# A change to a kernel

A Trainium2 kernel in raw Bass. Each change is traced through the code before it is run; then its result is given, and at the end why.

## The inputs

From the reference program:

~~~python
kernel_name = 'mk_gnn_preln_d2_gnn_r16_1deaf7'
~~~

The reference program's inputs, by name, type and shape:

~~~text
x: float32 [6250, 256]
src: int32 [100000]
dst: int32 [100000]
L0_gnn_Wp1: float32 [256, 256]
L0_gnn_bp1: float32 [256]
L0_gnn_Wm1: float32 [256, 512]
L0_gnn_bm1: float32 [256]
L0_gnn_Wm2: float32 [256, 512]
L0_gnn_bm2: float32 [256]
L0_gnn_Wm3: float32 [256, 512]
L0_gnn_bm3: float32 [256]
L0_gnn_ln2_g: float32 [256]
L0_gnn_ln2_b: float32 [256]
L0_gnn_ln3_g: float32 [256]
L0_gnn_ln3_b: float32 [256]
L1_gnn_Wq: float32 [256, 256]
L1_gnn_bq: float32 [256]
L1_gnn_Wk: float32 [256, 256]
L1_gnn_bk: float32 [256]
L1_gnn_Wv: float32 [256, 256]
L1_gnn_bv: float32 [256]
L1_gnn_Wo: float32 [256, 256]
L1_gnn_bo: float32 [256]
~~~

## The kernel

This version passes the check below. Parts that the changes do not touch are left out, as marked.

~~~python
from contextlib import ExitStack
import concourse.bass as bass
from concourse import mybir
F32, BF16, I32, I16 = mybir.dt.float32, mybir.dt.bfloat16, mybir.dt.int32, mybir.dt.int16
ALU, ACT, AX = mybir.AluOpType, mybir.ActivationFunctionType, mybir.AxisListType
P = 128
D = 256
KC = D // P
HEADS = 8
HD = D // HEADS
EPS = 1e-5
NEG = -1e30
FAR = 1_000_000.0
ACC = D + HEADS
KV = 2 * D
STATE = ACC + HEADS
SLOT = 4
# ... lines 18 to 23 stand in the diff
LEVELS = COLS + P.bit_length() - 1
NODES = 8192
class Count:
    def __init__(self, sem, start=0):
        self.sem, self.base = sem, start
    def of(self, i, u, per=UN):
        return self.base + (i * per + (u + 1))
    def close(self, n):
        self.base += n
class Chain:
    def __init__(self, eng, sem):
        self.eng, self.sem, self.base = eng, sem, 0
    def inc(self, ins):
        ins.then_inc(self.sem, 1)
        self.base += 1
        return self.base
    def link(self, ins):
        self.eng.wait_ge(self.sem, self.inc(ins))
def staged(eng, steps, un, stages):
    stages = [(delay, stage, rest[0] if rest else steps) for delay, stage, *rest in stages]
    turns = -(-max(delay + count for delay, _, count in stages) // un)
    def turn(i, active):
        for u in range(un):
            started = []
            for delay, stage, count in stages:
# ... lines 49 to 51 left out
                parts = stage(i + d, uu)
# ... lines 53 to 58 left out
def gnn_kernel(nc, x, src, dst, wp1, bp1, wm1, bm1, wm2, bm2, wm3, bm3, g2, b2, g3, b3,
               wq, bq, wk, bk, wv, bv, wo, bo, out):
    N, E = x.shape[0], src.shape[0]
# ... lines 62 to 64 left out
    NB = -(-(-(-E // P)) // J)
    NB = -(-NB // UB) * UB
    CH = NB * J
    LASTE = E - (P - 1) * CH
    EMPTY = P * CH
    PAD = NT * P - 1
    RP = -(-(-(-(E + (SLOT - 1) * N) // SLOT)) // P)
    NBA = -(-(-(-RP // R)) // UB) * UB
    RP = NBA * R
    SL = RP * SLOT
    NOROW = P * RP
    assert 0 < TAIL < P and 0 < LASTE < CH and PAD >= N
    tab = nc.dram_tensor("tab", [NT * P, D], F32, kind="Internal").ap()
    hist = nc.dram_tensor("hist", [EMPTY + 1, D], F32, kind="Internal").ap()
# ... lines 79 to 90 left out
        return bass.AP(tensor=v.tensor, offset=v.offset, ap=[[0, n], [1, v.shape[0]]])
    with ExitStack() as top:
# ... lines 93 to 95 left out
        def sb(stack, name, shape, dt=F32):
            names[name] = names.get(name, 0) + 1
            return stack.enter_context(nc.sbuf_tensor(f"{name}_{names[name]}", shape, dt))
        def sem(name):
            return top.enter_context(nc.semaphore(name))
        X = sb(top, "X", [P, NT, D])
        src_ix = sb(top, "src_ix", [P, CH + 2 * J], I32)
        dst_ix = sb(top, "dst_ix", [P, max(CH + 2 * J, SL + UB * R * SLOT)], I32)
        reset = sb(top, "reset", [P, CH])
        row_reset = sb(top, "row_reset", [P, RP])
        row_node = sb(top, "row_node", [P, RP + UB * R], I32)
# ... lines 107 to 116 stand in the diff
        stat = sb(top, "stat", [P, UN, 6])
        mv = sb(top, "mv", [P, UN, 2])
        sd = sb(top, "sd", [P, UN])
        rstd = sb(top, "rstd", [P, NT])
        nmr = sb(top, "nmr", [P, NT])
        rows_upto = sb(top, "rows_upto", [P, NT])
        rows_own = sb(top, "rows_own", [P, NT])
        trio = top.enter_context(nc.psum_tensor("trio", [P, 3 * 512], F32))
        wide = top.enter_context(nc.psum_tensor("wide", [P, 3 * 512], F32))
        tail = top.enter_context(nc.psum_tensor("tail", [P, 2 * 512], F32))
        bank = [t[:, n * 512:(n + 1) * 512] for t in (trio, wide) for n in range(3)] + [tail[:, n * 512:(n + 1) * 512] for n in range(2)]
        bank = bank[0:3] + [bank[6]] + bank[3:6] + [bank[7]]
# ... lines 129 to 131 left out
        s_misc = Count(sem("s_misc"))
# ... lines 133 to 144 left out
        c_eix, c_batch, c_w, c_e = (Count(sem(n)) for n in ("c_eix", "c_batch", "c_w", "c_e"))
        s_held = {"vector": sem("s_held_v"), "pool": sem("s_held_p")}
        s_pe = Count(sem("s_pe"))
        s_dve = Count(sem("s_dve"))
        chain = Chain(nc.vector, sem("chain"))
# ... lines 150 to 166 left out
        ones = sb(top, "ones", [P, P])
        keys_of = {w: nc.dram_tensor(f"keys{w}", [P * w + 2], I32, kind="Internal").ap() for w in (CH, RP)}
        with scope() as st0:
            zrow = sb(st0, "zrow", [1, D + STATE])
            pad2 = sb(st0, "pad2", [1, 2], I32)
            with block() as blk:
                @blk.gpsimd
                def _(g):
                    g.memset(ident[:, :], 0.0).then_inc(s_const, 1)
                    g.memset(ones[:, :], 1.0).then_inc(s_const, 1)
                    g.memset(src_ix[:, :], PAD).then_inc(s_const, 1)
                    g.memset(row_node[:, :], PAD).then_inc(s_const, 1)
                    g.memset(dst_ix[:, :], PAD).then_inc(s_const, 1)
# ... lines 180 to 188 left out
                def _(sp):
                    for c in counts:
                        sp.sem_inc(c.sem, UN)
                    sp.dma_start(X[:, 0:NT - 1, :], x[0:(NT - 1) * P, :].rearrange("(t p) f -> p t f", p=P)).then_inc(s_load, 16)
                    sp.wait_ge(s_const, 11)
                    full = (P - 1) * CH
                    for dest, v in ((src_ix, src), (dst_ix, dst)):
                        sp.dma_start(dest[0:P - 1, 0:CH], v[0:full].rearrange("(p j) -> p j", j=CH)).then_inc(s_load, 16)
                        sp.dma_start(dest[P - 1:P, 0:LASTE], v[full:E].rearrange("(p j) -> p j", p=1)).then_inc(s_load, 16)
                    sp.dma_start(X[0:TAIL, NT - 1, :], x[(NT - 1) * P:N, :]).then_inc(s_load, 16)
                    sp.dma_start(hist[EMPTY:EMPTY + 1, :], zrow[:, 0:D]).then_inc(s_load, 16)
                    sp.dma_start(ahist[NOROW:NOROW + 1, :], zrow[:, D:D + STATE]).then_inc(s_load, 16)
                    for w, keys in keys_of.items():
                        sp.dma_start(keys[0:1].rearrange("(a b) -> a b", a=1), pad2[:, 0:1]).then_inc(s_load, 16)
                        sp.dma_start(keys[P * w + 1:P * w + 2].rearrange("(a b) -> a b", a=1), pad2[:, 1:2]).then_inc(s_load, 16)
# ... lines 204 to 222 stand in the diff
                g.iota(self.jpi[:, :], [[1, self.chains], [self.chains, self.CH // self.chains]], base=0, channel_multiplier=0).then_inc(s_const, 1)
                g.iota(self.first_i[:, :], [[0, 1]], base=0, channel_multiplier=self.CH).then_inc(s_const, 1)
            def sync(self, sp):
                CH, keys = self.CH, keys_of[self.CH]
                sp.dma_start(keys[1:P * CH + 1].rearrange("(p j) -> p j", j=CH), self.order[:, 0:CH]).then_inc(s_misc2.sem, 16)
                sp.wait_ge(s_misc2.sem, s_misc2.base + 16)
# ... lines 229 to 237 stand in the diff
                chain.inc(v.tensor_copy(self.firstf[:, :], self.first_i[:, :]))
                v.wait_ge(s_misc2.sem, s_misc2.base + 32)
                chain.link(v.tensor_copy(nearf[:, :], self.near[:, :]))
                chain.link(v.tensor_tensor(neq[:, :], nearf[:, 0:CH + 1], nearf[:, 1:CH + 2], ALU.not_equal))
                chain.inc(v.tensor_scalar(self.reset[:, :], neq[:, 0:CH], NEG, None, ALU.mult))
                chain.link(v.tensor_scalar(jp[:, :], jp[:, :], FAR, None, ALU.add))
# ... lines 244 to 268 stand in the diff
                at = chain.inc(v.bn_stats(stat[:, u, :], of_y(i, u)))
                yield
                hold(v, "vector", chain.sem, at)
                v.bn_aggr(mv[:, u, :], stat[:, u, :]).then_inc(c_stat.sem, 1)
            def recip(i, u):
                v.wait_ge(c_sd.sem, c_sd.of(i, u))
                tile = bass.ds(i * UN + u, 1)
                at = chain.inc(v.reciprocal(rstd[:, tile], sd[:, u:u + 1]))
                yield
                v.wait_ge(chain.sem, at)
# ... lines 279 to 284 left out
        def project(weights, emit, stores, store_sp, per_out, now, later, begin=None, shuffle=None):
            loaded = s_misc2.base + 16 * len(now)
            with scope() as st, block() as blk:
                h, hT = ring(st, "h"), ring(st, "hT")
                @blk.vector
                def _(v):
# ... lines 291 to 300 left out
                    stages = [(0, stats), (2, recip), (7, finish)]
                    if shuffle:
                        def first(i, u):
                            v.wait_ge(s_misc2.sem, loaded)
                            shuffle(v)
                            v.sem_inc(s_dve.sem, 1)
# ... lines 307 to 322 left out
                def _(pe):
# ... lines 324 to 337 left out
                    if shuffle:
                        pe.wait_ge(s_dve.sem, s_dve.base + 1)
# ... lines 340 to 361 left out
        def max_pass(G, side, tiles, marks=None):
            with block() as blk:
                @blk.gpsimd
                def _(g):
                    if marks:
                        marks.pool(g)
                    side.start_pool(g)
                    def gather(i, b):
                        g.wait_ge(c_eix.sem, c_eix.of(i, b, UB))
                        g.wait_ge(s_hs[b].sem, s_hs[b].base + i * 16)
                        for k in range(J):
                            g.indirect_dma_start(G[b][:, k, :], None, tab, bass.IndirectOffsetOnAxis(ix[:, b, k:k + 1], 0)).then_inc(s_eg[b].sem, 16)
# ... lines 374 to 412 stand in the diff
                    if marks:
                        marks.sync(sp)
                    side.sync(sp)
                    def store(i, b):
                        sp.wait_ge(c_batch.sem, c_batch.of(i, b, UB))
                        sp.dma_start(hist_p[:, bass.ds((i * UB + b) * J, J), :], G[b][:, :, :]).then_inc(s_hs[b].sem, 16)
                    staged(sp, NB, UB, tiles.sync(sp) + [(0, store)])
                    for b in range(UB):
# ... lines 421 to 434 stand in the diff
                s_hs[b].close(NB // UB * 16)
            if marks:
                marks.close()
            side.close()
            tiles.close()
        class LayerInput:
            def __init__(self, st, w, bias, from_x, to_x=None):
                self.w, self.bias, self.from_x, self.to_x = w, bias, from_x, to_x
                self.h, self.hT = sb(st, "h", [P, UB, D]), sb(st, "hT", [P, D])
                self.turned, self.product = bank[7][:, 0:D], bank[7][:, D:2 * D]
# ... lines 445 to 451 left out
            def scalar(self, a):
                def relu(i, b):
                    a.wait_ge(c_T.sem, c_T.of(i - 1, b, UB))
                    a.activation(self.h[:, b, :], X[:, i * UB + b, :], ACT.Relu, bias=nmr[:, bass.ds(i * UB + b, 1)],
                                 scale=rstd[:, bass.ds(i * UB + b, 1)]).then_inc(c_h.sem, 1)
                def evac(i, b):
                    a.wait_ge(c_T.sem, c_T.of(i, b, UB))
                    a.activation(self.hT[:, :], self.turned, ACT.Copy).then_inc(c_hT.sem, 1)
                return [(0, relu, NT)] if self.from_x else [], (0, evac, NT)
            def sync(self, sp):
                def load(i, b):
                    sp.wait_ge(c_T.sem, c_T.of(i - 1, b, UB))
                    sp.dma_start(self.h[:, b, :], tab_t[bass.ds(i * UB + b, 1), :, :].rearrange("a p f -> p (a f)")).then_inc(s_tile[b].sem, 16)
# ... lines 465 to 481 left out
            def close(self):
                for c in (c_T, c_hT, c_mm, c_keep):
                    c.close(NT)
                if self.from_x:
                    c_h.close(NT)
                else:
                    for b in range(UB):
                        s_tile[b].close(len(range(b, NT, UB)) * 16)
        def is_first(i, b, k=0, first=1):
            return isinstance(i, int) and i * UB + b < first and k == 0
        def times(i, b, per, k=None):
            return i * (UB * per) + (b * per + (per if k is None else k))
        class Sort:
            def __init__(self, st):
# ... lines 496 to 499 left out
                self.perm = sb(st, "perm", [P, 2 * (LEVELS - COLS) - 1, P])
# ... lines 501 to 503 left out
                self.before = sb(st, "before", [NT, P])
# ... lines 505 to 507 left out
                for k in range(1, LEVELS + 1):
                    for j in range(k - COLS - 1, -1, -1):
                        self.plan.append(("cross", k, j, q, made, swaps))
                        q, made, swaps = 1 - q, made + 1, swaps + 1
# ... lines 512 to 514 left out
                    for s in range(min(k, COLS) - 1, -1, -1):
# ... lines 516 to 518 left out
                        if after is None:
                            q, made = 0, made + 2
# ... lines 521 to 532 left out
            def step(self, v, n, slot, second):
# ... lines 534 to 625 left out
                def stage(i, b):
                    e = self.entry(i * UB + b, second)
                    if e[0] == "cross":
                        k, j, q, made, swaps = e[1:]
                        pe.wait_ge(self.perms, self.perms_all)
                        pe.wait_ge(self.ready, made)
                        by = self.perm[:, j if j == k - COLS - 1 else LEVELS - COLS + j, :]
                        for c in range(0, W, 512):
                            m = pe.matmul(self.swapped[:, c:c + 512], by, self.full[q][:, c:c + 512], start=True, stop=True)
                        m.then_inc(self.swaps, 1)
# ... lines 636 to 638 left out
                    def stage(i, b):
                        self.step(v, i * UB + b, at, second)
# ... lines 641 to 649 left out
                self.hot = sb(st, "hot", [P, sum(sizes)], BF16)
# ... lines 651 to 675 left out
                    def stage(i, b):
                        n = i * UB + b
                        if n >= UB:
                            v.wait_ge(self.mm, n - UB + 1)
                        v.tensor_tensor(to[b][:, :, :, :].rearrange("p k l e -> p (k l) e"), self.iota[:, None, 0:width].to_broadcast([P, 2 * J, width]),
                                        key[:, n * J:(n + 1) * J, :].rearrange("p k l -> p (k l)")[:, :, None].to_broadcast([P, 2 * J, width]),
                                        ALU.is_equal).then_inc(self.oh, 1)
# ... lines 683 to 691 left out
            def tensor(self, pe, turn_tile, multiply_tile):
                def count(i, b):
                    n = i * UB + b
                    pe.wait_ge(self.oh, 2 * n + 2)
                    for k in range(J):
                        m = pe.matmul(self.sums, self.low[b][:, k, :, :], self.high[b][:, k, :, :], start=(n == 0 and k == 0),
                                      stop=(n == NB - 1 and k == J - 1), skip_group_check=True)
                    m.then_inc(self.mm, 1)
                return [(0, self.sort.swap(pe, False)), turn_tile, (0, count), multiply_tile]
            def scalar(self, a, evac):
                return [evac]
            def close(self):
                pass
        class Sorting:
            KEEP_AT = 4
            def __init__(self, sort):
                self.sort = sort
# ... lines 709 to 718 left out
            def tensor(self, pe, turn_tile, multiply_tile):
                return [(0, self.sort.swap(pe, True)), turn_tile, multiply_tile]
            def scalar(self, a, evac):
                return [evac]
            def close(self):
                pass
# ... lines 725 to 727 left out
            def __init__(self, st, sort):
                self.sort = sort
                self.window, self.ti = (sb(st, n, [P, SL], I32) for n in ("window", "ti"))
                self.a, self.b = (sb(st, n, [P, SL]) for n in ("a", "b"))
                self.c = sort.full[1][:, 0:SL]
                self.moved = sb(st, "moved", [P, W // 2 + SL])
                self.first = sb(st, "first", [P, 1])
                self.own_i, self.own, self.at = sb(st, "own_i", [P, 1], I32), sb(st, "own", [P, 1]), sb(st, "at", [P, 1], I32)
                self.value, self.iota = trio[:, 0:SL], wide[:, 0:SL]
                self.looked, self.found, self.stored, self.taken = (sem("spread_" + n) for n in ("looked", "found", "stored", "taken"))
                self.const0 = const_base[0]
                const_base[0] += 2
                self.need = 0
# ... lines 741 to 752 left out
                def stage(i, b):
                    n = i * UB + b
                    if n == self.LOOK:
                        g.wait_ge(self.sort.table, 16)
                        g.indirect_dma_start(self.first[:, :], None, before_row, bass.IndirectOffsetOnAxis(row_node[:, 0:1], 0)).then_inc(self.looked, 16)
                    if n == self.TAKE:
                        g.wait_ge(self.stored, 16)
                        g.wait_ge(self.found, 1)
                        g.indirect_dma_start(self.window[:, :], None, in_order, bass.IndirectOffsetOnAxis(self.at[:, 0:1], 0)).then_inc(self.taken, 16)
# ... lines 762 to 769 left out
                    def stage(i, b):
                        q = 2 * (i * UB + b - self.BEGIN) + at
                        if q < 0:
                            return
                        if q < 16:
                            self.aim(v, q)
                        elif q < 16 + 4 * COLS:
                            self.move(v, (q - 16) % 4, COLS - 1 - (q - 16) // 4)
                        elif q < 18 + 4 * COLS:
                            self.put(v, q - 16 - 4 * COLS)
# ... lines 780 to 838 left out
            def tensor(self, pe, turn_tile, multiply_tile):
                return [turn_tile, multiply_tile]
            def scalar(self, a, evac):
                return [evac]
            def close(self):
                pass
        def divide(v, a, by, quot, rest, ti, tf):
            chain.link(v.tensor_scalar(tf, a, 1.0 / by, None, ALU.mult))
            chain.link(v.tensor_copy(ti, tf))
            chain.link(v.tensor_copy(quot, ti))
            chain.link(v.scalar_tensor_tensor(out=rest, in0=quot, scalar=-float(by), in1=a, op0=ALU.mult, op1=ALU.add))
            for op, bound, step in ((ALU.is_lt, 0.0, -1.0), (ALU.is_ge, float(by), 1.0)):
                chain.link(v.tensor_scalar(tf, rest, bound, step, op, ALU.mult))
                chain.link(v.tensor_tensor(quot, quot, tf, ALU.add))
                chain.link(v.scalar_tensor_tensor(out=rest, in0=tf, scalar=-float(by), in1=rest, op0=ALU.mult, op1=ALU.add))
        class RowNodes:
            def __init__(self, space):
                parts, start = [], 0
                for size in (RP, RP, UN * P, UN * P, UN * RP, 2 * RP):
                    parts.append(space[:, start:start + size])
                    start += size
                self.iota, self.all1, eq, gt, ge, ti = parts
                self.eq, self.gt, self.ge = (x.rearrange("p (u e) -> p u e", u=UN) for x in (eq, gt, ge))
                self.ti = ti.bitcast(I32)
                self.made, self.mm = Count(sem("node_made"), 0), Count(sem("node_mm"), 0)
                self.total = bank[7][:, 0:RP]
                self.const0 = const_base[0]
                const_base[0] += 1
# ... lines 867 to 881 left out
            def tensor(self, pe):
                def count(i, u):
                    pe.wait_ge(self.made.sem, self.made.base + (i * (UN * 3) + (u + 1) * 3))
                    first = isinstance(i, int) and i * UN + u == 0
                    pe.matmul(self.total, self.gt[:, u, :], self.all1, start=first, stop=True, skip_group_check=True)
                    pe.matmul(self.total, self.eq[:, u, :], self.ge[:, u, :], start=False, stop=True,
                              skip_group_check=True).then_inc(self.mm.sem, 1)
                return [(1, count)]
# ... lines 890 to 892 left out
        def find_rows(degrees, sort):
            HIGH, LOW = degrees.HIGH, degrees.LOW
            with ExitStack() as st, block() as blk:
                space, parts, start = degrees.hot[:, :].bitcast(F32), [], 0
# ... lines 897 to 900 left out
                ti, tot, cum, stepped = ti.bitcast(I32), sets[0:3], sets[3:6], sets[6:10]
# ... lines 902 to 908 left out
                def _(pe):
# ... lines 910 to 913 left out
                    pe.wait_ge(s_dve.sem, s_dve.base + 2)
# ... lines 915 to 917 left out
                    m.then_inc(s_pe.sem, 1)
                    pe.wait_ge(s_dve.sem, s_dve.base + 3)
                    pe.transpose(bank[7][0:NT, 0:P], cum[2], ident[:, :]).then_inc(s_pe.sem, 1)
                @blk.vector
                def _(v):
                    chain.link(v.tensor_copy(sums, degrees.sums))
                    v.sem_inc(s_dve.sem, 1)
                    v.wait_ge(s_pe.sem, s_pe.base + 1)
# ... lines 926 to 936 left out
                    chain.link(v.tensor_copy(rows_own[:, :], ti))
                    v.sem_inc(s_dve.sem, 1)
                    v.wait_ge(s_pe.sem, s_pe.base + 2)
                    for k, (own, none, dest) in enumerate(((by_dst, EMPTY, node_ix), (rows_own[:, :], NOROW, node_ix2), (by_src, 0, None))):
                        c, t = cum[k], tot[k]
                        chain.link(v.tensor_copy(t, bank[2 * k + 1][:, 0:NT]))
                        chain.link(v.tensor_tensor_scan(c, ones[:, 0:NT], t, 0.0, ALU.mult, ALU.add))
                        chain.link(v.tensor_tensor(c, c, t, ALU.subtract))
                        chain.link(v.tensor_tensor(c, bank[2 * k][:, 0:NT], c, ALU.add))
                        if dest is None:
                            chain.link(v.tensor_tensor(c, c, by_src, ALU.subtract))
                            continue
                        if k:
# ... lines 950 to 961 stand in the diff
                        chain.link(v.tensor_copy(dest[:, :], c))
                    chain.link(v.tensor_tensor(has, rows_own[:, :], rows_upto[:, :], ALU.subtract))
                    chain.link(v.scalar_tensor_tensor(out=cum[2], in0=has, scalar=float(SLOT), in1=cum[2], op0=ALU.mult, op1=ALU.add))
                    v.sem_inc(s_dve.sem, 1)
                    divide(v, rows_upto[:, :], RP, end_row[:, :], end_col[:, :], ti, has)
                    v.wait_ge(s_pe.sem, s_pe.base + 3)
                    chain.link(v.tensor_copy(sort.before[:, :], bank[7][0:NT, 0:P]))
                    v.sem_inc(s_dve.sem, 1)
                @blk.sync
                def _(sp):
                    sp.wait_ge(s_dve.sem, s_dve.base + 4)
# ... lines 973 to 1019 stand in the diff
                if nodes:
                    nodes.pool(g)
                def gather(i, u):
                    g.wait_ge(c_ix.sem, c_ix.of(i, u))
                    g.wait_ge(c_T.sem, c_T.of(i - 1, u))
                    g.indirect_dma_start(pool[:, u, 0:width], None, table, bass.IndirectOffsetOnAxis(nix[:, u:u + 1], 0)).then_inc(s_gat[u].sem, 16)
                staged(g, NT, UN, [(0, gather)])
        def place_ix(v, rows_of):
            def stage(i, u):
                v.wait_ge(s_gat[u].sem, s_gat[u].base + i * 16)
                v.tensor_copy(nix[:, u:u + 1], rows_of[:, bass.ds(i * UN + u, 1)]).then_inc(c_ix.sem, 1)
            return stage
        def combine(G, U, w, gain, bias, to_table, beside=None):
            residual = gain is not None
            with scope() as st, block() as blk:
# ... lines 1035 to 1045 left out
                def _(v):
# ... lines 1047 to 1059 left out
                    def scale(i, u):
                        v.wait_ge(c_z.sem, c_z.of(i, u))
                        at = chain.inc(v.tensor_tensor(o[:, u, :], o[:, u, :], gain[:, :], ALU.mult))
# ... lines 1063 to 1068 left out
                    stages = [(0, place_ix(v, node_ix)), (5, join)]
# ... lines 1070 to 1138 left out
        def attention_pass(st, state, empty):
# ... lines 1140 to 1160 left out
            with block() as blk:
# ... lines 1162 to 1171 left out
                def _(v):
                    def place(b, n):
                        if n < NBA:
                            v.tensor_copy(ix[:, b, 0:R * SLOT].rearrange("p (e r) -> p r e", r=R), of_slot[:, :, n, :]).then_inc(c_eix.sem, 1)
                            v.tensor_copy(ix[:, b, R * SLOT:R * SLOT + R], of_row[:, :, n]).then_inc(c_eix.sem, 1)
# ... lines 1177 to 1230 left out
                def _(sp):
                    def store(i, b):
                        sp.wait_ge(c_batch.sem, c_batch.of(i, b, UB))
                        sp.dma_start(ahist_p[:, bass.ds((i * UB + b) * R, R), :], state[b][:, :, :]).then_inc(s_hs[b].sem, 16)
                    staged(sp, NBA, UB, [(0, store)])
                    for b in range(UB):
                        sp.wait_ge(s_hs[b].sem, s_hs[b].base + (NBA // UB) * 16)
# ... lines 1238 to 1244 left out
        def carry_attention(state):
            last = state[UB - 1]
            G8 = P // HEADS
            ALL = P * R
            with ExitStack() as st, block() as blk:
                wide_z = sb(st, "wide_z", [P, 2, R, G8, HEADS])
                mc = sb(st, "mc", [P, ALL + 1])
                ar = sb(st, "ar", [P, 2, ALL])
                part = sb(st, "part", [P, 3, ALL])
                sc = sb(st, "sc", [P, 3, ALL + 1])
                found = sb(st, "found", [P, R, STATE])
                top_m = sb(st, "top_m", [P, R, HEADS])
# ... lines 1257 to 1262 stand in the diff
                    return ap.rearrange("p (n r) -> p r n", r=R)
                @blk.tensor
                def _(pe):
                    pe.wait_ge(s_dve.sem, s_dve.base + 1)
                    for r in range(R):
# ... lines 1268 to 1275 stand in the diff
                            t = pe.transpose(carried[:, r, k * P:(k + 1) * P], chains_of(a)[:, r, :], ident[:, :])
                    t.then_inc(s_pe.sem, 1)
                @blk.scalar
                def _(a):
                    a.wait_ge(s_dve.sem, s_dve.base + 2)
                    a.activation(ar[:, :, :], ar[:, :, :], ACT.Exp).then_inc(c_e.sem, 1)
                    a.wait_ge(s_dve.sem, s_dve.base + 4)
                    a.activation(e2[:, :, :, :], e2[:, :, :, :], ACT.Exp).then_inc(c_e.sem, 1)
# ... lines 1284 to 1289 stand in the diff
                    v.sem_inc(s_dve.sem, 1)
# ... lines 1291 to 1299 stand in the diff
                    for k in range(3):
                        chain.link(v.tensor_tensor(part[:, k, :], turned[k], ar[:, 0, :], ALU.mult))
                    for k in range(3):
                        chain.link(v.tensor_tensor_scan(sc[:, k, 1:ALL + 1], ar[:, 1, :], part[:, k, :], 0.0, ALU.mult, ALU.add))
                    v.sem_inc(s_dve.sem, 1)
                    v.wait_ge(s_pe.sem, s_pe.base + 2)
                    v.wait_ge(s_misc.sem, m0 + 16 * R)
                    over = carried[:, :, 3 * P:3 * P + HEADS]
                    chain.link(v.tensor_tensor(top_m[:, :, :], over, found[:, :, ACC:STATE], ALU.max))
                    chain.inc(v.tensor_tensor(e2[:, 0, :, :], found[:, :, ACC:STATE], top_m[:, :, :], ALU.subtract))
                    chain.link(v.tensor_tensor(e2[:, 1, :, :], over, top_m[:, :, :], ALU.subtract))
                    v.sem_inc(s_dve.sem, 1)
# ... lines 1312 to 1319 left out
                    v.sem_inc(s_dve.sem, 1)
                @blk.gpsimd
                def _(g):
                    g.wait_ge(s_dve.sem, s_dve.base + 1)
                    for r in range(R):
                        g.indirect_dma_start(found[:, r, :], None, ahist, bass.IndirectOffsetOnAxis(row_fix_ix[:, r:r + 1], 0),
                                             bounds_check=NOROW - 1, oob_is_err=False).then_inc(s_misc.sem, 16)
                    g.wait_ge(s_dve.sem, s_dve.base + 5)
                    for r in range(R):
                        g.indirect_dma_start(ahist, bass.IndirectOffsetOnAxis(row_fix_ix[:, r:r + 1], 0), found[:, r, :], None,
                                             bounds_check=NOROW - 1, oob_is_err=False).then_inc(s_misc.sem, 16)
                    g.wait_ge(s_misc.sem, m0 + 32 * R)
# ... lines 1332 to 1335 left out
        def finish(w, bias):
            with ExitStack() as st, block() as blk:
# ... lines 1338 to 1341 left out
                def _(v):
                    def divide(i, u):
                        v.wait_ge(s_gat[u].sem, s_gat[u].base + (i * 16 + 16))
                        at = chain.inc(v.reciprocal(rz[:, u, :], pool[:, u, D:ACC]))
                        yield
                        v.wait_ge(chain.sem, at)
                        v.tensor_tensor(h[:, u, :].rearrange("p (d h) -> p d h", h=HEADS),
                                        pool[:, u, 0:D].rearrange("p (d h) -> p d h", h=HEADS),
                                        rz[:, u, None, :].to_broadcast([P, HD, HEADS]), ALU.mult).then_inc(c_h.sem, 1)
                    def join(i, u):
                        v.wait_ge(c_mm.sem, c_mm.of(i, u))
                        v.wait_ge(s_st[u].sem, s_st[u].base + i * 16)
                        at = chain.inc(v.tensor_tensor(o[:, u, :], ps_small(u), bias[:, :], ALU.add))
# ... lines 1355 to 1398 left out
        with scope() as l0:
# ... lines 1400 to 1406 left out
            with scope() as t:
# ... lines 1408 to 1415 left out
                def emit1(v, i, u):
                    at = chain.inc(v.tensor_tensor(o[:, u, :], ps_small(u), v_p1[:, :], ALU.add))
                    yield
                    v.wait_ge(chain.sem, at)
                    v.tensor_scalar(o[:, u, :], o[:, u, :], 0.0, None, ALU.max).then_inc(c_out.sem, 1)
                def store1(sp, i, u):
                    sp.dma_start(tab_t[bass.ds(i * UN + u, 1), :, :].rearrange("a p f -> p (a f)"), o[:, u, :]).then_inc(s_st[u].sem, 16)
                project([(lambda k: w_p1[:, k, :], ps_small)], emit1, 1, store1, 1, now, later)
            all_loaded()
            with scope() as g:
                G = [sb(g, f"G{b}", [P, J, D]) for b in range(UB)]
                end_row, end_col = sb(g, "end_row", [P, NT]), sb(g, "end_col", [P, NT])
# ... lines 1428 to 1434 stand in the diff
                combine(G, U, w_m1b, None, None, True, RowNodes(G[0][:, :, :].rearrange("p k f -> p (k f)").bitcast(BF16)))
                with scope() as c:
                    max_pass(G, Sorting(sort), LayerInput(c, w_m2a, v_m2, False))
                carry_max(G)
# ... lines 1439 to 1445 stand in the diff
        empty = sb(top, "empty", [P, SL])
        with scope() as l1:
            w_q, w_o = sb(l1, "w_q", [P, KC, D]), sb(l1, "w_o", [P, KC, D])
            w_kv = sb(l1, "w_kv", [P, KC, 2 * D])
            v_q, v_o, v_kv = sb(l1, "v_q", [P, D]), sb(l1, "v_o", [P, D]), sb(l1, "v_kv", [P, 2 * D])
            later = [(w_o[:, :, :], chunks(wo)), (v_o[:, :], rows(bo))]
            with scope() as t:
                as_given = sb(t, "as_given", [P, 2, KC, D])
# ... lines 1454 to 1470 left out
                def emit2(v, i, u):
                    at = chain.inc(v.tensor_tensor(okv[:, u, 0:2 * D], ps_wide(u), v_kv[:, :], ALU.add))
                    yield
                    v.wait_ge(chain.sem, at)
                    v.scalar_tensor_tensor(out=o[:, u, :], in0=ps_small(u), scalar=SC, in1=v_q[:, :], op0=ALU.mult, op1=ALU.add).then_inc(c_out.sem, 1)
                def store2(sp, i, u):
                    sp.dma_start(qtab_t[bass.ds(i * UN + u, 1), :, :].rearrange("a p f -> p (a f)"), o[:, u, :]).then_inc(s_st[u].sem, 16)
                    sp.dma_start(kvtab_t[bass.ds(i * UN + u, 1), :, :].rearrange("a p f -> p (a f)"), okv[:, u, :]).then_inc(s_st[u].sem, 16)
# ... lines 1479 to 1508 left out
~~~

## The check

Each version is built for the chip and then run in the instruction-level simulator with its race detector on. The run must end, and the outputs must be finite and agree with the reference within bounds. A version can fail by a data race, a semaphore race, a deadlock, NaN or inf, wrong values, a read of memory that it has not written, or a refusal by the build. The simulator fills memory that was never written with NaN and refuses most reads of bytes that still belong to an earlier tile.

## Change 1, to the kernel above

~~~diff
--- before.py
+++ after.py
@@ -18,6 +18,8 @@
 R = 3
 UN = 7
 J = 9
+C = 3
+STEPS = J // C
 UB = 3
 W = 1024
 COLS = W.bit_length() - 1
@@ -107,10 +109,10 @@
         ident = sb(top, "ident", [P, P])
         node_ix = sb(top, "node_ix", [P, NT], I32)
         node_ix2 = sb(top, "node_ix2", [P, NT], I32)
-        fix_ix = sb(top, "fix_ix", [P, 1], I32)
+        fix_ix = sb(top, "fix_ix", [P, C], I32)
         row_fix_ix = sb(top, "row_fix_ix", [P, R], I32)
-        Rrow = sb(top, "Rrow", [P, P])
-        row_Rrow = sb(top, "row_Rrow", [P, P * R])
+        flag = sb(top, "flag", [P, C])
+        row_flag = sb(top, "row_flag", [P, R])
         eps = sb(top, "eps", [P, 1])
         ix = sb(top, "ix", [P, UB, R * SLOT + R], I32)
         nix = sb(top, "nix", [P, UN], I32)
@@ -204,19 +206,17 @@
                     sp.wait_ge(s_load, 16 * 12)
             loads = 12
         class Marks:
-            def __init__(self, st, order, CH, reset, fix, passing, space, chains=1):
-                self.order, self.CH, self.reset, self.fix, self.passing, self.chains = order, CH, reset, fix, passing, chains
+            def __init__(self, st, order, CH, reset, fix, flag, space, chains):
+                self.order, self.CH, self.reset, self.fix, self.flag, self.chains = order, CH, reset, fix, flag, chains
                 parts, start = [], 0
-                for size in (CH + 2, CH + 2, CH + 1, CH, CH, P * chains):
+                for size in (CH + 2, CH + 2, CH + 1, CH, CH):
                     parts.append(space[:, start:start + size])
                     start += size
-                self.near, self.nearf, self.neq, self.jp, self.jpi, self.flagw = parts
+                self.near, self.nearf, self.neq, self.jp, self.jpi = parts
                 self.near, self.jpi = self.near.bitcast(I32), self.jpi.bitcast(I32)
                 self.first_i = sb(st, "first_i", [P, 1], I32)
                 self.firstf = sb(st, "firstf", [P, 1])
                 self.end = sb(st, "end", [P, chains])
-                self.flag = sb(st, "flag", [P, chains])
-                self.flagw = self.flagw.rearrange("p (n c) -> p n c", c=chains)
                 self.const0 = const_base[0]
                 const_base[0] += 2
             def pool(self, g):
@@ -229,9 +229,9 @@
                 sp.dma_start(self.near[:, :], bass.AP(tensor=keys.tensor, offset=keys.offset, ap=[[CH, P], [1, CH + 2]])).then_inc(s_misc2.sem, 16)
             def vector(self, v):
                 CH, jp, nearf, neq, end, flag = self.CH, self.jp, self.nearf, self.neq, self.end, self.flag
-                C = self.chains
+                chains = self.chains
                 def chained(ap):
-                    return ap.rearrange("p (c n) -> p c n", c=C)
+                    return ap.rearrange("p (c n) -> p c n", c=chains)
                 own, fresh = chained(nearf[:, 1:CH + 1]), chained(neq[:, 0:CH])[:, :, 0]
                 v.wait_ge(s_const, self.const0 + 2)
                 chain.inc(v.tensor_copy(jp[:, :], self.jpi[:, :]))
@@ -244,25 +244,14 @@
                 chain.inc(v.memset(chained(self.reset[:, 0:CH])[:, :, 0], NEG))
                 chain.link(v.scalar_tensor_tensor(out=jp[:, :], in0=neq[:, 1:CH + 1], scalar=-FAR, in1=jp[:, :],
                                                   op0=ALU.mult, op1=ALU.add))
-                chain.inc(v.tensor_tensor(flag[:, :], own[:, :, 0], own[:, :, CH // C - 1], ALU.not_equal))
+                chain.inc(v.tensor_tensor(flag[:, :], own[:, :, 0], own[:, :, CH // chains - 1], ALU.not_equal))
                 chain.link(v.tensor_reduce(end[:, :], chained(jp[:, :]), AX.X, ALU.min))
                 chain.inc(v.tensor_tensor(flag[:, :], flag[:, :], fresh, ALU.max))
                 chain.link(v.scalar_tensor_tensor(out=end[:, :], in0=fresh, scalar=FAR,
                                                   in1=end[:, :], op0=ALU.mult, op1=ALU.add))
-                chain.inc(v.tensor_tensor(self.flagw[:, :, :], ident[:, :, None].to_broadcast([P, P, C]),
-                                          flag[:, None, :].to_broadcast([P, P, C]), ALU.mult))
                 chain.link(v.tensor_scalar(end[:, :], end[:, :], self.firstf[:, 0:1], None, ALU.add))
                 chain.link(v.tensor_copy(self.fix[:, :], end[:, :]))
-                v.sem_inc(s_dve.sem, 1)
-                v.wait_ge(s_pe.sem, s_pe.base + 1)
-                chain.link(v.tensor_scalar(self.passing[:, :], bank[3][:, 0:P * C], NEG, None, ALU.mult))
-            def tensor(self, pe):
-                pe.wait_ge(s_dve.sem, s_dve.base + 1)
-                pe.matmul(bank[3][:, 0:P * self.chains], ones[:, :], self.flagw[:, :, :].rearrange("p n c -> p (n c)"),
-                          start=True, stop=True).then_inc(s_pe.sem, 1)
             def close(self):
-                s_dve.close(1)
-                s_pe.close(1)
                 s_misc2.close(32)
         def norm_stages(v, a, of_y):
             def stats(i, u):
@@ -374,39 +363,41 @@
                     staged(g, NB, UB, [(0, gather), (0, side.pool(g))])
                 @blk.vector
                 def _(v):
-                    chain.link(v.memset(G[UB - 1][:, J - 1, :], 0.0))
+                    chain.link(v.memset(G[UB - 1][:, J - C:J, :], 0.0))
+                    def place(b, n):
+                        if n < NB:
+                            v.tensor_copy(ix[:, b, 0:J].rearrange("p (j c) -> p c j", c=C),
+                                          src_ix[:, 0:CH].rearrange("p (c s) -> p c s", c=C)[:, :, n * STEPS:(n + 1) * STEPS]).then_inc(c_eix.sem, 1)
                     for m in range(2):
-                        v.tensor_copy(ix[:, m, 0:J], src_ix[:, m * J:(m + 1) * J]).then_inc(c_eix.sem, 1)
+                        place(m, m)
                     if marks:
                         marks.vector(v)
                     side.start(v)
-                    done = [0]
+                    done = [0] * J
                     def fold(k):
                         def stage(i, b):
-                            n = i * UB + b
+                            n, (j, c) = i * UB + b, divmod(k, C)
                             if k == 0:
                                 v.wait_ge(s_eg[b].sem, s_eg[b].base + (i * (16 * J) + 16 * J))
-                                if not is_first(i, b):
-                                    v.wait_ge(c_batch.sem, c_batch.of(i, b - 1, UB))
-                            before = G[b][:, k - 1, :] if k else G[(b - 1) % UB][:, J - 1, :]
-                            ins = v.scalar_tensor_tensor(out=G[b][:, k, :], in0=before, scalar=reset[:, bass.ds(n * J + k, 1)],
+                            if k == C - 1 and n:
+                                v.wait_ge(c_batch.sem, c_batch.of(i, b - 1, UB))
+                            elif j or n:
+                                v.wait_ge(chain.sem, done[k - C if j else k - C + J])
+                            before = G[b][:, k - C, :] if j else G[(b - 1) % UB][:, J - C + c, :]
+                            at = c * (CH // C) + n * STEPS + j
+                            ins = v.scalar_tensor_tensor(out=G[b][:, k, :], in0=before, scalar=reset[:, at:at + 1],
                                                          in1=G[b][:, k, :], op0=ALU.add, op1=ALU.max)
                             if k == J - 1:
                                 ins.then_inc(c_batch.sem, 1)
                             else:
-                                done[0] = chain.inc(ins)
-                        return stage
-                    def folded(k):
-                        def stage(i, b):
-                            if k < J - 1:
-                                v.wait_ge(chain.sem, done[0])
+                                done[k] = chain.inc(ins)
                             if k == 0:
-                                v.tensor_copy(ix[:, (b + 2) % UB, 0:J], src_ix[:, bass.ds((i * UB + b) * J + 2 * J, J)]).then_inc(c_eix.sem, 1)
+                                place((b + 2) % UB, n + 2)
                         return stage
                     fillers, own = side.vector(v), {side.KEEP_AT: tiles.vector(v)}
                     stages = []
                     for k in range(J):
-                        stages += [(0, fold(k))] + fillers.get(k, []) + own.get(k, []) + [(0, folded(k))]
+                        stages += [(0, fold(k))] + fillers.get(k, []) + own.get(k, [])
                     staged(v, NB, UB, stages)
                 @blk.sync
                 def _(sp):
@@ -421,14 +412,12 @@
                         sp.wait_ge(s_hs[b].sem, s_hs[b].base + (NB // UB) * 16)
                 @blk.tensor
                 def _(pe):
-                    if marks:
-                        marks.tensor(pe)
                     staged(pe, NB, UB, side.tensor(pe, *tiles.tensor(pe)))
                 @blk.scalar
                 def _(a):
                     fill, evac = tiles.scalar(a)
                     staged(a, NB, UB, fill + side.scalar(a, evac))
-            c_eix.close(NB + 2)
+            c_eix.close(NB)
             c_batch.close(NB)
             for b in range(UB):
                 s_eg[b].close(NB // UB * 16 * J)
@@ -950,12 +939,12 @@
                             chain.inc(v.tensor_copy(rows_upto[:, :], c))
                         chain.link(v.tensor_scalar(has, own, 0.0, None, ALU.is_gt))
                         chain.link(v.tensor_scalar(c, c, -1.0, None, ALU.add))
-                        if k:
-                            quot, rest, sub, step = stepped
-                            divide(v, c, RP, quot, rest, ti, sub)
-                            divide(v, rest, NBA, quot, step, ti, sub)
-                            chain.link(v.scalar_tensor_tensor(out=c, in0=step, scalar=R - 1.0, in1=c, op0=ALU.mult, op1=ALU.add))
-                            chain.link(v.scalar_tensor_tensor(out=c, in0=quot, scalar=1.0 - NBA, in1=c, op0=ALU.mult, op1=ALU.add))
+                        quot, rest, sub, step = stepped
+                        wide_by, chains = ((CH, C), (RP, R))[k]
+                        divide(v, c, wide_by, quot, rest, ti, sub)
+                        divide(v, rest, wide_by // chains, quot, step, ti, sub)
+                        chain.link(v.scalar_tensor_tensor(out=c, in0=step, scalar=chains - 1.0, in1=c, op0=ALU.mult, op1=ALU.add))
+                        chain.link(v.scalar_tensor_tensor(out=c, in0=quot, scalar=1.0 - wide_by // chains, in1=c, op0=ALU.mult, op1=ALU.add))
                         chain.link(v.tensor_scalar(c, c, -float(none), None, ALU.add))
                         chain.link(v.tensor_tensor(c, c, has, ALU.mult))
                         chain.link(v.tensor_scalar(c, c, float(none), float(none), ALU.add, ALU.min))
@@ -973,47 +962,63 @@
                     sp.dma_start(before_row.rearrange("(t p) o -> t (p o)", p=P), sort.before[:, :]).then_inc(sort.table, 16)
             s_dve.close(4)
             s_pe.close(3)
+        def pass_flags(v, flags, made, chains):
+            return v.tensor_tensor(made.rearrange("p (n c) -> p n c", c=chains), ident[:, :, None].to_broadcast([P, P, chains]),
+                                   flags[:, None, :].to_broadcast([P, P, chains]), ALU.mult)
         def carry_max(G):
-            last = G[UB - 1][:, J - 1, :]
+            last = G[UB - 1][:, J - C:J, :]
+            ALL = P * C
             with ExitStack() as st, block() as blk:
-                scanned = sb(st, "scanned", [P, KC, P])
-                found = sb(st, "found", [P, D])
+                room = G[0][:, :, :].rearrange("p k f -> p (k f)")
+                made, blocked = room[:, 0:ALL], room[:, ALL:2 * ALL]
+                scanned = room[:, 2 * ALL:(2 + KC) * ALL].rearrange("p (k n) -> p k n", k=KC)
+                found = G[1][:, 0:C, :]
+                carried = wide.rearrange("p (c x) -> p c x", c=C)[:, :, 0:D]
                 m0 = s_misc.base
+                def chains_of(ap):
+                    return ap.rearrange("p (n c) -> p c n", c=C)
                 @blk.tensor
                 def _(pe):
                     for k in range(KC):
-                        t = pe.transpose(bank[0][:, k * P:(k + 1) * P], last[:, k * P:(k + 1) * P], ident[:, :])
-                    t.then_inc(s_pe.sem, 1)
+                        for c in range(C):
+                            pe.transpose(chains_of(bank[k][:, 0:ALL])[:, c, :], last[:, c, k * P:(k + 1) * P], ident[:, :])
+                    pe.wait_ge(s_dve.sem, s_dve.base + 1)
+                    pe.matmul(bank[7][:, 0:ALL], ones[:, :], made, start=True, stop=True).then_inc(s_pe.sem, 1)
                     pe.wait_ge(s_dve.sem, s_dve.base + 2)
-                    for k in range(KC):
-                        t = pe.transpose(bank[1][:, k * P:(k + 1) * P], scanned[:, k, :], ident[:, :])
+                    for c in range(C):
+                        for k in range(KC):
+                            t = pe.transpose(carried[:, c, k * P:(k + 1) * P], chains_of(scanned[:, k, :])[:, c, :], ident[:, :])
                     t.then_inc(s_pe.sem, 1)
                 @blk.vector
                 def _(v):
-                    chain.link(v.memset(found[:, :], 0.0))
+                    chain.inc(v.memset(found, 0.0))
+                    chain.inc(v.memset(scanned[:, :, 0:1], NEG))
+                    chain.link(pass_flags(v, flag, made, C))
                     v.sem_inc(s_dve.sem, 1)
-                    chain.link(v.memset(scanned[:, :, 0:1], NEG))
                     v.wait_ge(s_pe.sem, s_pe.base + 1)
+                    chain.link(v.tensor_scalar(blocked, bank[7][:, 0:ALL], NEG, None, ALU.mult))
                     for k in range(KC):
-                        chain.link(v.tensor_tensor_scan(scanned[:, k, 1:P], Rrow[:, 0:P - 1], bank[0][:, k * P:(k + 1) * P - 1],
-                                                        NEG, ALU.add, ALU.max))
+                        chain.inc(v.tensor_tensor_scan(scanned[:, k, 1:ALL], blocked[:, 0:ALL - 1], bank[k][:, 0:ALL - 1], NEG, ALU.add, ALU.max))
+                    v.wait_ge(chain.sem, chain.base)
                     v.sem_inc(s_dve.sem, 1)
                     v.wait_ge(s_pe.sem, s_pe.base + 2)
-                    v.wait_ge(s_misc.sem, m0 + 16)
-                    chain.link(v.tensor_tensor(found[:, :], bank[1][:, 0:D], found[:, :], ALU.max))
+                    v.wait_ge(s_misc.sem, m0 + 16 * C)
+                    chain.link(v.tensor_tensor(found, carried, found, ALU.max))
                     v.sem_inc(s_dve.sem, 1)
                 @blk.gpsimd
                 def _(g):
                     g.wait_ge(s_dve.sem, s_dve.base + 1)
-                    g.indirect_dma_start(found[:, :], None, hist, bass.IndirectOffsetOnAxis(fix_ix[:, 0:1], 0),
-                                         bounds_check=EMPTY - 1, oob_is_err=False).then_inc(s_misc.sem, 16)
+                    for c in range(C):
+                        g.indirect_dma_start(found[:, c, :], None, hist, bass.IndirectOffsetOnAxis(fix_ix[:, c:c + 1], 0),
+                                             bounds_check=EMPTY - 1, oob_is_err=False).then_inc(s_misc.sem, 16)
                     g.wait_ge(s_dve.sem, s_dve.base + 3)
-                    g.indirect_dma_start(hist, bass.IndirectOffsetOnAxis(fix_ix[:, 0:1], 0), found[:, :], None,
-                                         bounds_check=EMPTY - 1, oob_is_err=False).then_inc(s_misc.sem, 16)
-                    g.wait_ge(s_misc.sem, m0 + 32)
+                    for c in range(C):
+                        g.indirect_dma_start(hist, bass.IndirectOffsetOnAxis(fix_ix[:, c:c + 1], 0), found[:, c, :], None,
+                                             bounds_check=EMPTY - 1, oob_is_err=False).then_inc(s_misc.sem, 16)
+                    g.wait_ge(s_misc.sem, m0 + 32 * C)
             s_pe.close(2)
             s_dve.close(3)
-            s_misc.close(32)
+            s_misc.close(32 * C)
         def node_gathers(blk, pool, table, width, last, nodes=None):
             @blk.gpsimd
             def _(g):
@@ -1257,6 +1262,7 @@
                 e2 = sb(st, "e2", [P, 2, R, HEADS])
                 add = sb(st, "add", [P, R, ACC])
                 turned = [bank[k][:, 0:ALL] for k in range(4)]
+                made, blocked = sb(st, "made", [P, ALL]), sb(st, "blocked", [P, ALL])
                 carried = wide.rearrange("p (r x) -> p r x", r=R)
                 m0 = s_misc.base
                 def chains_of(ap):
@@ -1268,8 +1274,8 @@
                         ins = (last[:, r, 0:P], last[:, r, P:2 * P], wide_z[:, 0, r, :, :].rearrange("p a b -> p (a b)"),
                                wide_z[:, 1, r, :, :].rearrange("p a b -> p (a b)"))
                         for k, a in enumerate(ins):
-                            t = pe.transpose(chains_of(turned[k])[:, r, :], a, ident[:, :])
-                    t.then_inc(s_pe.sem, 1)
+                            pe.transpose(chains_of(turned[k])[:, r, :], a, ident[:, :])
+                    pe.matmul(bank[7][:, 0:ALL], ones[:, :], made[:, :], start=True, stop=True).then_inc(s_pe.sem, 1)
                     pe.wait_ge(s_dve.sem, s_dve.base + 3)
                     for r in range(R):
                         for k, a in enumerate((sc[:, 0, 0:ALL], sc[:, 1, 0:ALL], sc[:, 2, 0:ALL], mc[:, 0:ALL])):
@@ -1284,6 +1290,7 @@
                 @blk.vector
                 def _(v):
                     chain.inc(v.memset(found[:, :, :], 0.0))
+                    chain.link(pass_flags(v, row_flag, made[:, :], R))
                     for k in range(2):
                         chain.link(v.tensor_copy(wide_z[:, k, :, :, :], last[:, :, None, D + k * HEADS:ACC + k * HEADS]
                                                  .to_broadcast([P, R, G8, HEADS])))
@@ -1291,9 +1298,10 @@
                     chain.inc(v.memset(mc[:, 0:1], NEG))
                     chain.link(v.memset(sc[:, :, 0:1], 0.0))
                     v.wait_ge(s_pe.sem, s_pe.base + 1)
-                    chain.link(v.tensor_tensor_scan(mc[:, 1:ALL + 1], row_Rrow[:, :], turned[3], NEG, ALU.add, ALU.max))
+                    chain.link(v.tensor_scalar(blocked[:, :], bank[7][:, 0:ALL], NEG, None, ALU.mult))
+                    chain.link(v.tensor_tensor_scan(mc[:, 1:ALL + 1], blocked[:, :], turned[3], NEG, ALU.add, ALU.max))
                     chain.inc(v.tensor_tensor(ar[:, 0, :], turned[3], mc[:, 1:ALL + 1], ALU.subtract))
-                    chain.link(v.tensor_tensor(ar[:, 1, :], mc[:, 0:ALL], row_Rrow[:, :], ALU.add))
+                    chain.link(v.tensor_tensor(ar[:, 1, :], mc[:, 0:ALL], blocked[:, :], ALU.add))
                     chain.link(v.tensor_tensor(ar[:, 1, :], ar[:, 1, :], mc[:, 1:ALL + 1], ALU.subtract))
                     v.sem_inc(s_dve.sem, 1)
                     v.wait_ge(c_e.sem, c_e.base + 1)
@@ -1428,7 +1436,7 @@
                 sort = Sort(g)
                 with scope() as c:
                     degrees = Degrees(c, sort)
-                    marks = Marks(c, dst_ix, CH, reset, fix_ix, Rrow, degrees.hot[:, :].bitcast(F32))
+                    marks = Marks(c, dst_ix, CH, reset, fix_ix, flag, degrees.hot[:, :].bitcast(F32), C)
                     max_pass(G, degrees, LayerInput(c, w_m1a, v_m1, True), marks)
                     find_rows(degrees, sort)
                 carry_max(G)
@@ -1439,7 +1447,7 @@
                 combine(G, U, w_m2b, v_g2, v_b2, True)
                 with scope() as c:
                     spread = Spread(c, sort)
-                    row_marks = Marks(c, row_node, RP, row_reset, row_fix_ix, row_Rrow, sort.perm[:, :, :].rearrange("p m f -> p (m f)"), R)
+                    row_marks = Marks(c, row_node, RP, row_reset, row_fix_ix, row_flag, sort.perm[:, :, :].rearrange("p m f -> p (m f)"), R)
                     max_pass(G, spread, LayerInput(c, w_m3a, v_m3, False, v_b3), row_marks)
                 carry_max(G)
                 combine(G, U, w_m3b, v_g3, None, False)
~~~

### Trace

1. The diff, in order.
- New constants `C = 3` and `STEPS = J // C = 3`.
- `fix_ix` widens to [P, C]. `Rrow` and `row_Rrow` go; `flag` [P, C] and `row_flag` [P, R] arrive.
- `Marks` loses `flagw`, `passing` and its PE half, with one `s_dve` and one `s_pe` count.
- `max_pass`: `place`, `fold` on three chains, `folded` removed, `c_eix.close(NB)`.
- `find_rows`: the position remap now also runs for k=0.
- `pass_flags` is new; `carry_max` is rebuilt over G[0], G[1], banks 0, 1, 7 and `wide`.
- `carry_attention` makes `blocked` itself, through bank 7.
- The two `Marks(...)` calls change.

2. Layout. k splits as j = k // 3, c = k % 3. `place` puts chain c, step 3n+j into `ix[:, b, k]`, and fold reads `at = c * (CH // C) + n * STEPS + j`. CH = 9·NB, so each chain has 3·NB steps. For n=0, k=4: c=1, j=1, column 3·NB+1 on both sides. For the last batch, steps 3NB-3 to 3NB-1 stay inside. `store` puts slot k at hist column 9n+k = 3s+c, with s the step in the chain.

3. Remap in `find_rows`, k=0. Position p·CH + c·S + s, with S = CH // 3. The first divide gives the remainder in the partition; the second gives quot = c, step = s. Adding 2s and (1-S)c yields p·CH + 3s + c, the hist column of step 2. For k=1, `wide_by // chains` is RP // R = NBA, the old constant. `Marks` agrees: the iota `[[1, chains], [chains, CH // chains]]` numbers chain c, step s as c+3s, and `firstf` adds p·CH.

4. Fold dependencies on the Vector engine. First trip, n=0: k=0, 1, 2 read G[2][:, 6:9], zeroed by a `chain.link`. k=3 waits done[0], k=4 done[1], up to k=8 on done[5]. Middle trip: k=0 waits the previous done[6], k=1 done[7], and k=2 takes the `c_batch` branch, because k=8 increments `c_batch` and not `chain`. `c_batch.of(i, b - 1, UB)` is base+n, which batch n-1 reaches. All nine reads follow their writers.

5. Does the store see k=6 and k=7? `store` waits only on `c_batch`, incremented by k=8, and k=8 itself waits for done[5]. The skill describes the Vector queue as strict FIFO. `stats` and `recip` also each wait for their own `at` on the shared `chain` count, which leans on increments arriving in queue order. Under that order k=8's increment follows k=6 and k=7. No certain fault here.

6. The removed `folded`: which waits went with it? The old k=0 form ran `v.wait_ge(chain.sem, done[0])` and then the `ix` copy that increments `c_eix`. At that point the only fold read of the previous batch's buffer in this batch, `G[(b - 1) % UB][:, J - 1, :]` at k=0, had completed. That increment therefore also freed the buffer for the gather two batches later.

7. The new form. `place((b + 2) % UB, n + 2)` is issued inside the k=0 stage, ahead of k=1 and k=2. Those two now read `G[(b - 1) % UB][:, 7, :]` and `[:, 8, :]`. With UB = 3, (b+2) % 3 equals (b-1) % 3: the gather of batch n+2 writes that same buffer. Its waits are `c_eix.of(i, b, UB)` and `s_hs[b].base + i * 16`.
Count for n=0: `place` at m = 0, 1 gives c_eix 2, and `place(2, 2)` in fold 0 gives 3. Gather 2 waits for exactly 3, and for `s_hs[2]` at base+0, which is already met. It then writes G[2][:, 0] to G[2][:, 8]. Fold k=1 of batch 0 reads G[2][:, 7], and k=2 reads G[2][:, 8], both issued after the increment that released the gather.

8. Is another order present? For n=3, the gather of batch 5 writes G[2], waiting c_eix 6 and the store of batch 2. That store waits `c_batch` 3, which precedes fold 3's k=2 and does not follow it; k=1 of batch 3 is likewise not implied. The Pool queue's earlier gathers wait on earlier counts. In `Spread`, the printed Pool waits are `sort.table`, `stored` and `found` at two particular n. The Pool side of `Degrees` is left out, so a wait there is unseen; batch 0 of the other passes has the same gap. DMA latency usually makes the write late, but that is timing, not order. The reads and the DMA writes of G[(b-1) % 3][:, 7:9] are unordered.

9. `carry_max`. `room` is G[0], 2304 columns; made, blocked and scanned take (2+2)·384 = 1536. `found` lies in G[1], `last` in G[2]: disjoint. Banks 0 and 1 take 384 columns each, bank 7 takes 384, and `carried` uses the three `wide` banks at 256 columns each. Every matmul output stays in one 2 KiB bank. PE waits dve 1 before reading `made`, and `s_pe` 1 lands after the transposes too, matmuls finishing in program order. Column 0 of `scanned` is memset; columns 1 to 383 come from the scans, followed by `v.wait_ge(chain.sem, chain.base)`. `found` is memset before dve 1, the gathers follow, and the max waits `m0 + 16 * C`. Closes are 2, 3 and 96: consistent.

10. `carry_attention`: `made` is linked before the first `sem_inc`, which PE awaits; the matmul into bank 7 carries the `s_pe` increment; `blocked` is linked before its scan. VectorE takes at most one PSUM input in each of these instructions. `Marks.close` drops exactly the two counts whose increments vanished, and `c_eix.close(NB)` matches 2 + (NB-2) increments under `if n < NB`.

11. Weighing. Values, counts and shapes come out consistent. What remains is the buffer reuse of steps 6 to 8: the `c_eix` release now precedes two reads of the buffer that it frees. A detector that goes by order should report the gather's write of G[2] against fold k=1 or k=2, already in the first `max_pass` unless an unseen Pool wait covers it, and in a later pass otherwise. The forecast is a data race.

Verdict before the run: it fails with a data race (chance of passing: 22 in 100).

### Result

The version failed with a data race.

~~~text
RaceCondition: Single-core race (core 0)
WRITE(G2_1) without proper synchronization with prior op READ(G2_1) which is DVE instruction #323, but this WRITE is only synchronized with DVE instructions through #322. The current op is SDMA packets on SWDGE queue 0 (qPoolDynamic) engines 0,1,2,3,4,5,6,7,8,9,10,11,12,13,14,15 (#25 on engine 0).
Prior Instruction I-4273 : DVE TensorScalarPtr out=[dt.float32@G0_1_set+256:[[2304, 128], [1, 256]]] in=[dt.float32@G2_1_set+1792:[[2304, 128], [1, 256]], dt.float32@reset_1_set+261:[[783, 128], [1, 1]], dt.float32@G0_1_set+256:[[2304, 128], [1, 256]]] op0=AluOpType.add reverse0=False op1=AluOpType.max reverse1=False apply_transpose=False is_tensor_scalar_addr=False is_scalar_tensor_tensor=True is_tensor_tensor_scan=False negate_second_output=False  update:S[chain]++1
Current Instruction I-1781 :  PL DMACopy out=[dt.float32@G2_1_set+1792:[[2304, 128], [1, 256]]] in=[dt.float32@tab_set:[[256, 6272], [1, 256]], dt.int32@ix_1_set+37:[[45, 128], [1, 1]], R[Pool_last_index_1779]] queue=qPoolDynamic mode=Copy oob_is_err=True cce_op=AluOpType.bypass single_packet=False ant_dge_precooked=False  update:S[s_eg2]+=16
~~~

## Trying a fix

Trace step 7 found it: I-4273 is batch 0's fold k=1, DVE #323, reading slot 7 (`G2_1_set+1792`); I-1781 is batch 2's gather into that slot, ordered only through #322. The release belongs after fold k=2 completes; no second printed slip appears.

~~~diff
--- before.py
+++ after.py
@@ -392,5 +392,6 @@
                             else:
                                 done[k] = chain.inc(ins)
-                            if k == 0:
+                            if k == C - 1:
+                                v.wait_ge(chain.sem, done[k])
                                 place((b + 2) % UB, n + 2)
                         return stage
~~~

Waiting for `done[2]` also counts `done[0]` and `done[1]`, so all three reads of the previous buffer finish before `c_eix` releases its gather. The number and order of `c_eix` increments stay the same. The later release passes the fillers of k=1, whose waits are partly unseen, but a deadlock there is unlikely. The greater risk is what the early stop hid: the store's ordering behind k=6 and k=7, the remap or `carry_max`. A pass is likely. Chance of passing: 83 in 100.

The patched version passed the check.

The pass confirms that the release of a buffer after fold k=2's wait satisfies the check, and that no hidden fault fails it; the patched version was not run on a chip. It cures the fault and keeps the three chains. It gives up the earlier release of the gather and makes the Vector queue wait for fold k=2. The remark about the fillers' waits is a guess at left-out lines.

## Why change 1 failed

Where no drain or barrier stands between them, the waits ahead of a DMA that rewrites a ring buffer must together cover the completion of every earlier engine read of that buffer, because the DMA is then ordered behind those reads only by what these waits cover. The Trainium skill's overview calls unsynchronised access to the same memory a real hazard, so a chip is exposed; whether bytes are overwritten there depends on timing. Before the change one wait in `folded` covered the sole carried read.

The trace in hindsight. The forecast was right. Steps 6 to 8 decided it, and they hold: the buffer identity, the `c_eix` count that releases the gather, and the reads issued after that release. Step 8's open doubt, an unseen Pool wait in `Degrees`, is settled: the read is DVE instruction #323, fewer than the 783 folds of one pass, so the error fell in the first `max_pass`, the one with `Degrees`, and nothing covered it. Step 5 leaned on in-order increments, without a wait in `store` for k=6 and k=7; the patched version keeps those lines, so the simulator accepts them, which settles nothing about the chip. The message names only k=1; that k=2 would race as well follows from the code, not from the run.

To carry over. When a change adds reads of a ring buffer or moves the increment that releases it, check that the waits of the buffer's next writer together cover the completion of every one of those reads, not only the first.
